# A change to a kernel

A Trainium2 kernel in raw Bass. Each change is traced through the code before it is run; then its result is given, and at the end why.

## The inputs

From the reference program:

~~~python
kernel_name = 'mk_adaln_attn_ffn_d2_seqx_r4_0f3c48'
~~~

The reference program's inputs, by name, type and shape:

~~~text
x: float32 [4, 512, 512]
fside_BxSxS_0: float32 [4, 512, 512]
cond_512: float32 [4, 128]
L0_cond_w: float32 [512]
L0_cond_u: float32 [512]
L0_attn_Wq: float32 [512, 512]
L0_attn_Wk: float32 [512, 512]
L0_attn_Wv: float32 [512, 512]
L0_attn_Wo: float32 [512, 512]
L0_attn_bo: float32 [512]
L0_cond2_w: float32 [512]
L0_cond2_u: float32 [512]
L0_ffn_rg_w: float32 [16, 512]
L0_ffn_ru_w: float32 [16, 512]
L0_ffn_extra_scale: float32 [16]
L0_ffn_extra_bias: float32 [16]
L0_ffn_Wg: float32 [16, 352, 512]
L0_ffn_Wu: float32 [16, 352, 512]
L0_ffn_Wd: float32 [16, 512, 352]
L0_ffn_Sg: float32 [704, 512]
L0_ffn_Su: float32 [704, 512]
L0_ffn_Sd: float32 [512, 704]
L1_cond_w: float32 [512]
L1_cond_u: float32 [512]
L1_attn_conv_w: float32 [512, 1, 4]
L1_attn_conv_b: float32 [512]
L1_attn_xproj_w: float32 [160, 512]
L1_attn_dtproj_w: float32 [512, 128]
L1_attn_dtproj_b: float32 [512]
L1_attn_A_log: float32 [512, 16]
L1_attn_D_skip: float32 [512]
L1_cond2_w: float32 [512]
L1_cond2_u: float32 [512]
L1_ffn_conv_w: float32 [512, 2]
L1_ffn_Wq: float32 [512, 256]
L1_ffn_Wk: float32 [512, 256]
L1_ffn_Wv: float32 [512, 512]
L1_ffn_Wg: float32 [512, 512]
L1_ffn_router_w: float32 [16, 32, 2]
L1_ffn_Wout: float32 [512, 512]
~~~

## The kernel

This version passes the check below. Parts that the changes do not touch are left out, as marked.

~~~python
from contextlib import ExitStack
import concourse.bass as bass
from concourse import mybir
F32 = mybir.dt.float32
I32 = mybir.dt.int32
U32 = mybir.dt.uint32
BF16 = mybir.dt.bfloat16
ALU = mybir.AluOpType
ACT = mybir.ActivationFunctionType
AX = mybir.AxisListType
ZERO = 1
P = 128
NB = 4
T = 512
C = 512
NC = C // P
NT = T // P
NK = NB * NC
NLAYER = 4
HEADS = 16
DH = C // HEADS
HG = P // DH
MASKED = -1.0e30
NS = 16
DTR = 128
EPS = 1e-5
E = 16
TOPK = 4
I = 352
# ... lines 30 to 32 left out
NBLK = NTOK * TOPK // P + E
# ... lines 34 to 40 left out
        self.eng, self.sem, self.base, self.n = eng, sem, 0, 0
# ... lines 42 to 45 left out
    def sync(self):
        self.eng.wait_ge(self.sem, ZERO + self.base + self.n)
    def enter(self, i, per_iteration):
        self.outer = (self.base, self.n, per_iteration)
        self.base, self.n = self.base + self.n + i * per_iteration, 0
    def leave(self, iterations):
        base, n, per = self.outer
        assert self.n == per, (self.n, per)
        self.base, self.n = base, n + per * iterations
def build(nc, io):
    ctx = ExitStack()
    with ctx:
        fresh = []
        def sem(name, stack=None):
            fresh.append((stack or ctx).enter_context(nc.semaphore(name)))
            return fresh[-1]
        def plain_sem(name):
            return ctx.enter_context(nc.semaphore(name))
# ... lines 64 to 70 left out
        def sb(name, shape, dt=F32, stack=None):
            return (stack or ctx).enter_context(nc.sbuf_tensor(name, shape, dt))
# ... lines 73 to 81 left out
        X = sb("X", [P, NK * T])
        ident = sb("ident", [P, P])
# ... lines 84 to 86 left out
        psum = [ctx.enter_context(nc.psum_tensor(f"bank{i}", [P, T], F32)) for i in range(8)]
        Xe = nc.dram_tensor("Xe_scratch", [NBLK * P, C], F32, kind="Internal").ap()
        Ye = nc.dram_tensor("Ye_scratch", [NBLK * P, C], F32, kind="Internal").ap()
        G_dram = nc.dram_tensor("G_scratch", [NLAYER * NK, P, T], F32, kind="Internal").ap()
# ... lines 91 to 120 left out
        def wkv_vector(dve, m, s, lk, own, euv_here=False):
# ... lines 122 to 263 left out
        attention(nc, io, {**locals(), "sem": stage_sem, "pair": lambda n: [stage_sem(n + "0"), stage_sem(n + "1")]})
# ... lines 265 to 269 left out
    sb, sem, pair, X, ident, psum, G_dram = (g[k] for k in ("sb", "sem", "pair", "X", "ident", "psum", "G_dram"))
# ... lines 271 to 287 left out
        gt = sb("gt", [P, NC * T], stack=st)
# ... lines 289 to 317 left out
        USES = 20 // 2
# ... lines 319 to 322 left out
                def load_g(k):
                    sp.dma_start(gt[:].rearrange("p (c t) -> p c t", c=NC),
                                 G_dram[k:k + NC].rearrange("c p t -> p c t")).then_inc(a_g, 16)
# ... lines 326 to 414 left out
                def row(b):
                    pe.wait_ge(a_r, ZERO + b + 1)
                    pe.wait_ge(a_w[0], ZERO + 16)
                    for tt in range(NT):
                        project(b, use_v[tt], lambda c: r[:, c, tt * P:tt * P + P], lambda c: wv[:, c, :])
                    for part in range(2):
                        pe.wait_ge(a_w[1 + part], ZERO + 16)
                        project_qk(b, 0, part)
                    for s in range(STEPS + 4):
                        if s < STEPS:
                            scores(b, s)
                        if 2 <= s < STEPS + 2:
                            transposes(b, s - 2)
                        if s >= 4:
                            context(b, s - 4)
                        if s % 16 == 7 and s > 16:
                            turn(b, s // 16 - 1)
                        if s % 16 in (8, 10) and s // 16 + 1 < NC:
                            project_qk(b, s // 16 + 1, s % 16 // 10)
                    turn(b, NC - 1)
                    use = use_t[NC - 1]
                    pe.wait_ge(a_pf[use % 2], ZERO + b * USES + use // 2 + 1)
                    pe.wait_ge(a_w[3], ZERO + 16)
                    for m in range(NC):
                        project(b, use_o[m], lambda c: wo[:, c, m * P:m * P + P], lambda c: cT[:, c, :])
# ... lines 440 to 444 left out
                def evict(b, use, out, scale=1.0):
                    act.wait_ge(a_pr[use % 2], ZERO + b * USES + use // 2 + 1)
                    act.activation(out, ps_p[use % 2][:], ACT.Copy, scale=scale).then_inc(a_pf[use % 2], 1)
# ... lines 448 to 459 left out
                def sigmoid(b):
                    act.activation(r[:].rearrange("p c t -> p (c t)"), X[:, bass.ds(b * NC * T, NC * T)], ACT.Sigmoid
                                   ).then_inc(a_sig, 1)
# ... lines 463 to 503 left out
                def gated(b):
                    dve.wait_ge(a_g, ZERO + b * 16 + 16)
                    dve.wait_ge(a_sig, ZERO + b + 1)
                    dve.tensor_tensor(r[:].rearrange("p c t -> p (c t)"), r[:].rearrange("p c t -> p (c t)"), gt[:],
                                      ALU.mult).then_inc(a_r, 1)
# ... lines 509 to 563 left out
def experts(nc, io, g):
    sb, sem, pair, X, ident, psum, G_dram = (g[k] for k in ("sb", "sem", "pair", "X", "ident", "psum", "G_dram"))
# ... lines 566 to 568 left out
    with ExitStack() as keep:
        endm = sb("endm", [P, E + WBUF], I32, stack=keep)
        slot = sb("slot", [P, NBLK], I32, stack=keep)
# ... lines 572 to 586 left out
        m_sc = g["plain_sem"]("m_sc")
# ... lines 588 to 591 left out
        b_w = g["plain_sem"]("b_w")
        g["start"]()
        with ExitStack() as st:
# ... lines 595 to 606 left out
            before = sb("before", [P, P], stack=st)
# ... lines 608 to 623 left out
            with nc.Block() as block:
                @block.sync
                def _(sp):
                    def load_g(b):
                        sp.dma_start(R[:, b * NC:b * NC + NC, :],
                                     G_dram[NK + b * NC:NK + b * NC + NC].rearrange("c p t -> p c t")
                                     ).then_inc(m_g[b], 16)
# ... lines 631 to 756 left out
                def _(dve):
# ... lines 758 to 770 left out
                    def add_shared(b):
                        for c in range(NC):
# ... lines 773 to 775 left out
                            dve.tensor_tensor(xk, xk, ps_y[p][:], ALU.add).then_inc(s_yf[p], 1)
# ... lines 777 to 801 left out
                    dve.tensor_scalar(flat["M"], flat["rank"], TOPK - 0.5, None, ALU.is_lt).then_inc(m_M, 1)
# ... lines 803 to 849 left out
        GW, DW = NC * I, len(IJ) * C
        UN = 4
        with ExitStack() as st:
# ... lines 853 to 862 left out
            ps_x, ps_g, ps_u, ps_h, ps_y = psum[0:2], psum[2:4], psum[4:6], psum[6], psum[7]
# ... lines 864 to 866 left out
            with nc.Block() as block:
                @block.sync
                def _(sp):
                    def load(n, m, p):
                        sp.wait_ge(b_tx[p], ZERO + m)
                        sp.dma_start(xg[p][:], Xe[bass.ds(n * P, P)]).then_inc(b_x[p], 16)
                    def store(n, p):
                        sp.wait_ge(b_ye, ZERO + n + 1)
                        sp.dma_start(Ye[bass.ds(n * P, P)], ys[p][:]).then_inc(b_st[p], 16)
# ... lines 876 to 902 left out
                    for p in range(2):
                        sp.wait_ge(b_st[p], ZERO + 16 * NBLK // 2)
                        sp.wait_ge(g["wk_store"][p], ZERO + 16 * 2 * NK)
                @block.gpsimd
                def _(pool):
                    def load(e, s, first=False):
                        if not first:
                            done = pool.value_load(endm[0:1, bass.ds(e, 1)], min_val=0, max_val=NBLK)
                            pool.wait_ge(b_y, ZERO + done)
# ... lines 912 to 930 left out
                def _(pe):
                    def turn_x(n, m, p):
                        pe.wait_ge(b_x[p], ZERO + m * 16 + 16)
                        pe.wait_ge(b_xt[p], ZERO + m)
                        for c in range(NC):
                            mm = pe.transpose(ps_x[p][:, c * P:c * P + P], xg[p][:, c * P:c * P + P], ident[:])
                        mm.then_inc(b_tx[p], 1)
                    def gate(n, m, p, par):
                        pe.wait_ge(b_xt[p], ZERO + m + 1)
                        pe.wait_ge(b_h[p], ZERO + m)
                        for c in range(NC):
                            mm = pe.matmul(ps_g[p][:, 0:I], xgT[p][:, c, :], wg[:, bass.ds(par * GW + c * I, I)],
                                           start=c == 0, stop=c == NC - 1)
                        mm.then_inc(b_gate[p], 1)
                    def up(n, m, p, par):
                        for c in range(NC):
                            mm = pe.matmul(ps_u[p][:, 0:I], xgT[p][:, c, :], wu[:, bass.ds(par * GW + c * I, I)],
                                           start=c == 0, stop=c == NC - 1)
                        mm.then_inc(b_gu[p], 1)
                    def turn_h(n, m, p):
                        pe.wait_ge(b_h[p], ZERO + m + 1)
                        pe.wait_ge(b_hte, ZERO + n)
                        for j, (at, w) in enumerate(IJ):
                            mm = pe.transpose(ps_h[0:w, j * P:j * P + P], h[p][:, at:at + w], ident[:])
                        mm.then_inc(b_ht, 1)
                    def down(n, m, p, par):
                        pe.wait_ge(b_hte, ZERO + n + 1)
                        pe.wait_ge(b_ye, ZERO + n)
                        for j, (at, w) in enumerate(IJ):
                            mm = pe.matmul(ps_y[:], hT[p][0:w, j, :], wd[0:w, bass.ds(par * DW + j * C, C)],
                                           start=j == 0, stop=j == len(IJ) - 1)
                        mm.then_inc(b_y, 1)
                    def slot_of(n):
                        return pe.value_load(slot[0:1, bass.ds(n, 1)], min_val=0, max_val=WBUF - 1)
                    def body(i, first=False, last=False):
                        par = None if first else slot_of(i * UN - 1)
                        for q in range(UN):
                            n, m, p = i * UN + q, i * 2 + q // 2, q % 2
                            before = (n - 1, m - 1 + p, 1 - p, par)
# ... lines 970 to 976 left out
                            if q < UN - 1 or not last:
                                turn_x(n + 1, m + p, 1 - p)
                            if q or not first:
                                down(*before)
                    turn_x(0, 0, 0)
                    body(0, first=True)
                    with pe.Fori(1, NBLK // UN - 1) as i:
                        body(i)
                    body(NBLK // UN - 1, last=True)
# ... lines 986 to 988 left out
                def _(act):
                    def evict_x(n, m, p):
                        act.wait_ge(b_tx[p], ZERO + m + 1)
                        act.activation(xgT[p][:].rearrange("p c t -> p (c t)"), ps_x[p][:], ACT.Copy
                                       ).then_inc(b_xt[p], 1)
                    def evict_y(n, m, p):
                        act.wait_ge(b_y, ZERO + n + 1)
                        act.wait_ge(b_st[p], ZERO + m * 16)
                        act.activation(ys[p][:], ps_y[:], ACT.Copy).then_inc(b_ye, 1)
                    def body(i, tiles, first=False, last=False):
                        for q in range(UN):
# ... lines 1000 to 1002 left out
                            if q < UN - 1 or not last:
# ... lines 1004 to 1010 left out
                    with act.Fori(1, WITH) as i:
                        body(i, True)
                    with act.Fori(WITH, NBLK // UN - 1) as i:
                        body(i, False)
                    body(NBLK // UN - 1, False, last=True)
                    evict_y(NBLK - 1, NBLK // 2 - 1, 1)
                @block.vector
                def _(dve):
# ... lines 1019 to 1038 left out
                            dve.wait_ge(b_gu[p], ZERO + m + 1)
                            dve.tensor_tensor(h[p][:], sl[p][:], ps_u[p][:, 0:I], ALU.mult).then_inc(b_h[p], 1)
                            if tiles:
                                for _ in range(5):
                                    next(tile)
                    body(0, True, first=True)
                    for start, stop, tiles in ((1, WITH, True), (WITH, NBLK // UN - 1, False)):
                        with dve.Fori(start, stop) as i:
                            own.enter(i - start, UN + (2 * (g["WKV_OWN"] + 1) if tiles else 0))
                            body(i, tiles)
                            own.leave(stop - start)
                    body(NBLK // UN - 1, False)
                    evict_h(NBLK - 1, NBLK // 2 - 1, 1)
# ... lines 1052 to 1142 stand in the diff
                        pool.wait_ge(d_done[p], ZERO + t // NT)
                    for k in range(TOPK):
                        pool.indirect_dma_start(
# ... lines 1146 to 1163 stand in the diff
                    b, tt = t // NT, t % NT
                    pe.wait_ge(d_y[tt], 16 * TOPK * (b + 1))
                    pe.wait_ge(d_dg[tt], ZERO + TOPK * (b + 1))
                    if tt == 0 and b:
                        pe.wait_ge(d_x, ZERO + b * NC)
                    for c in range(NC):
                        for k in range(TOPK):
# ... lines 1171 to 1381 stand in the diff
                        dve.wait_ge(d_done[p], ZERO + b)
                    for k in range(TOPK):
# ... lines 1384 to 1401 stand in the diff
    L = NB
    DK = C // 2
    HK, HV = DK // HEADS, C // HEADS
    f_in, f_g, f_sig, f_r, f_cv, f_xs, f_own, f_o, f_std, f_sc, f_d, f_st, f_var, f_out = (
        sem(n) for n in ("f_in", "f_g", "f_sig", "f_r", "f_cv", "f_xs", "f_own", "f_o", "f_std", "f_sc", "f_d",
                         "f_st", "f_var", "f_out"))
    f_p, f_pf = ([sem(f"{n}{j}") for j in range(4)] for n in ("f_p", "f_pf"))
    f_wt = [sem(f"f_wt{j}") for j in range(4)]
    f_t, f_te, f_w = (pair(n) for n in ("f_t", "f_te", "f_w"))
    g["start"]()
    with ExitStack() as st:
        wqk, wv, wg, wo = (sb(f"f_w{n}", [P, NC, C], stack=st) for n in ("qk", "v", "g", "o"))
        gt = sb("f_gt", [P, NK, P], stack=st)
        r = sb("f_rt", [P, NK, P], stack=st)
        cv = sb("f_conv", [P, NK, P], stack=st)
        xs = sb("f_xst", [P, NK, P], stack=st)
# ... lines 1418 to 1426 left out
        xo = sb("f_xo", [P, NK, P], stack=st)
        cs = sb("f_cs", [P, 2, L, HK // 2], stack=st)
        taps = sb("f_taps", [P, NC, 2], stack=st)
# ... lines 1430 to 1436 left out
        ps_p, ps_t, ps_w = psum[0:4], psum[4:6], psum[6:8]
        JT = T // P
        with nc.Block() as block:
            @block.sync
            def _(sp):
                sp.dma_start(taps[:], io["ftaps"]).then_inc(f_in, 16)
                sp.dma_start(cs[:].rearrange("p a l d -> p (a l d)"), io["cs"].to_broadcast([P, 2 * L * HK // 2])
                             ).then_inc(f_in, 16)
                sp.dma_start(rr[:].rearrange("p a c -> p (a c)"), io["fr"].to_broadcast([P, 2 * C])).then_inc(f_in, 16)
                def load(t):
                    if t:
                        sp.wait_ge(f_r, ZERO + t)
                    sp.dma_start(gt[:], G_dram[3 * NK:4 * NK].rearrange("k p t -> p k t")[:, :, t * P:t * P + P]
                                 ).then_inc(f_g, 16)
                load(0)
                for i, (w, n) in enumerate(((wqk, "Wqk"), (wv, "fWv"), (wg, "fWg"), (wo, "fWout"))):
                    sp.dma_start(w[:], io[n].rearrange("(c p) n -> p c n", p=P)).then_inc(f_wt[i], 16)
                load(1)
                for t in range(JT):
# ... lines 1456 to 1458 left out
                    sp.dma_start(io["out"].rearrange("k p t -> p k t")[:, :, t * P:t * P + P], xo[:]
# ... lines 1460 to 1462 left out
            def _(pe):
                def project(t):
                    pe.wait_ge(f_xs, ZERO + t + 1)
                    for l in range(L):
                        for j, w in enumerate((wqk, wv, wg)):
# ... lines 1468 to 1472 left out
                            for c in range(NC):
                                mm = pe.matmul(ps_p[use % 4][:], xs[:, l * NC + c, :], w[:, c, :],
                                               start=c == 0, stop=c == NC - 1)
                            mm.then_inc(f_p[use % 4], 1)
                def output(t):
                    pe.wait_ge(f_o, ZERO + t + 1)
                    for l in range(L):
                        if t or l >= 2:
                            pe.wait_ge(f_te[l % 2], ZERO + t * 2 + l // 2)
                        for c in range(NC):
                            mm = pe.transpose(ps_t[l % 2][:, c * P:c * P + P], o[:, l, c * P:c * P + P], ident[:])
                        mm.then_inc(f_t[l % 2], 1)
                    for p in range(2):
                        pe.wait_ge(f_te[p], ZERO + t * 2 + 2)
                    for m in range(NC):
                        if t or m >= 2:
                            pe.wait_ge(f_out, ZERO + t * NC + m - 1)
                        for c in range(NC):
                            mm = pe.matmul(ps_w[m % 2][:], wo[:, c, m * P:m * P + P], oT[:, c, :],
                                           start=c == 0, stop=c == NC - 1)
                        mm.then_inc(f_w[m % 2], 1)
# ... lines 1494 to 1500 left out
            def _(act):
                def sigmoid(t):
                    if t:
                        act.wait_ge(f_cv, ZERO + t * 2 * NC)
                    act.activation(r[:], X[:].rearrange("p (k t) -> p k t", k=NK)[:, :, t * P:t * P + P], ACT.Sigmoid
                                   ).then_inc(f_sig, 1)
# ... lines 1507 to 1509 left out
                def evict(t, use):
                    l, j = use // 3, use % 3
                    act.wait_ge(f_p[use % 4], ZERO + t * 3 + use // 4 + 1)
                    if use == 0 and t >= 2:
                        act.wait_ge(f_o, ZERO + t - 1)
                    ps = ps_p[use % 4]
                    if j == 0:
                        act.activation(qk[t % 2][:, l, 0:DK], ps[:, 0:DK], ACT.Silu)
                        ins = act.activation(qk[t % 2][:, l, DK:], ps[:, DK:], ACT.Copy)
                    elif j == 1:
                        ins = act.activation(v[t % 2][:, l, :], ps[:], ACT.Copy)
                    else:
                        ins = act.activation(gate[t % 2][:, l, :], ps[:], ACT.Silu)
                    ins.then_inc(f_pf[use % 4], 1)
# ... lines 1524 to 1529 left out
                for t in range(JT):
                    for use in range(3 * L):
# ... lines 1532 to 1535 left out
                        if use == 5:
                            act.wait_ge(f_d, ZERO + t * 2 + 1)
                            act.activation(tiny["sc_"][:], tiny["ad"][:], ACT.Sigmoid).then_inc(f_sc, 1)
# ... lines 1539 to 1547 left out
                    for l in range(L):
                        act.wait_ge(f_t[l % 2], ZERO + t * 2 + l // 2 + 1)
                        act.activation(oT[:, :, l * P:l * P + P], ps_t[l % 2][:].rearrange("p (c t) -> p c t", c=NC),
                                       ACT.Copy).then_inc(f_te[l % 2], 1)
# ... lines 1552 to 1554 left out
            def _(dve):
# ... lines 1556 to 1564 left out
                def convolve(t):
                    dve.wait_ge(f_g, ZERO + t * 16 + 16)
                    dve.wait_ge(f_sig, ZERO + t + 1)
                    dve.tensor_tensor(r[:], r[:], gt[:], ALU.mult).then_inc(f_r, 1)
                    if t:
                        dve.wait_ge(f_xs, ZERO + t)
                    dve.wait_ge(f_r, ZERO + t + 1)
                    for c in range(NC):
                        dve.tensor_scalar(cv[:, c::NC, :], r[:, c::NC, :], taps[:, c, 1:2], None, ALU.mult
                                          ).then_inc(f_cv, 1)
                    dve.wait_ge(f_cv, ZERO + t * 2 * NC + NC)
                    for c in range(NC):
                        dve.scalar_tensor_tensor(cv[:, NC + c::NC, :], r[:, c:NK - NC:NC, :], taps[:, c, 0:1],
                                                 cv[:, NC + c::NC, :], ALU.mult, ALU.add).then_inc(f_cv, 1)
                def add(t, m):
                    dve.wait_ge(f_w[m % 2], ZERO + t * 2 + m // 2 + 1)
                    if m == 0 and t:
                        dve.wait_ge(f_st, ZERO + t * 16)
                    dve.tensor_tensor(xo[:, m::NC, :],
                                      X[:].rearrange("p (k t) -> p k t", k=NK)[:, m::NC, t * P:t * P + P],
                                      ps_w[m % 2][:].rearrange("p (l t) -> p l t", l=L), ALU.add).then_inc(f_out, 1)
# ... lines 1586 to 1706 left out
    io = {k: nc.dram_tensor("in_" + k, a.shape, mybir.dt.from_np(a.dtype), kind="ExternalInput").ap()
          for k, a in arrays.items()}
# ... lines 1709 to 1712 left out
~~~

## The check

Each version is built for the chip and then run in the instruction-level simulator with its race detector on. The run must end, and the outputs must be finite and agree with the reference within bounds. A version can fail by a data race, a semaphore race, a deadlock, NaN or inf, wrong values, a read of memory that it has not written, or a refusal by the build. The simulator fills memory that was never written with NaN and refuses most reads of bytes that still belong to an earlier tile. The race detector takes semaphore waits and drains, with what follows from them, as order. Queue order serves between TensorE's matmuls and transposes, except in the row-tile case below; on another engine it does not order a compute instruction's write after an earlier compute instruction's read, whatever the distance. It also counts as data races, when nothing orders them, two engines on one PSUM bank and 32-partition quadrant, reads included; two matmuls from different row tiles of one tiling mode into one bank and quadrant; and two Pool instructions in which different Q7 cores both read or both write the same 16 partitions, the cores being counted from each operand's start partition. A wait on an engine's compute instruction covers its earlier compute instructions. Most reads of SBUF or PSUM bytes last written under another tensor's name are refused, padding included.

## Change 1, to the kernel above

~~~diff
--- before.py
+++ after.py
@@ -1052,91 +1052,78 @@
                     g["own_after_blocks"] = own.n
 def state_space(nc, io, g):
     sb, sem, pair, X, ident, psum, G_dram = (g[k] for k in ("sb", "sem", "pair", "X", "ident", "psum", "G_dram"))
-    BC_dram = nc.dram_tensor("BC_scratch", [2 * NS, T], F32, kind="Internal").ap()
+    C_dram = nc.dram_tensor("C_scratch", [NS, T], F32, kind="Internal").ap()
     RING = 4
     TAPS = 4
-    ON_PE = 2
-    v_in, v_c, v_g, v_sig, v_r, v_u, v_x, v_dt, v_bc0, v_bcs0, v_bc, v_dl, v_abs, v_ln, v_du = (
-        sem(n) for n in ("v_in", "v_c", "v_g", "v_sig", "v_r", "v_u", "v_x", "v_dt", "v_bc0", "v_bcs0", "v_bc", "v_dl", "v_abs",
-                         "v_ln", "v_du"))
+    PAD = TAPS - 1
+    ALL = NB * NS
+    W_CONV, W_DT, W_DL, W_BC, USES = 0, NC, NC + 1, 2 * NC + 1, 2 * NC + 2
+    v_in, v_c, v_sig, v_r, v_u, v_x, v_bc, v_cst, v_du, v_dl, v_a, v_dg = (
+        sem(n) for n in ("v_in", "v_c", "v_sig", "v_r", "v_u", "v_x", "v_bc", "v_cst", "v_du", "v_dl", "v_a", "v_dg"))
+    v_g = [sem(f"v_g{b}") for b in range(NB)]
+    v_w, v_wf, v_soft, v_ln = (sem(n) for n in ("v_w", "v_wf", "v_soft", "v_ln"))
+    v_b, v_db = sem("v_b"), sem("v_db")
     v_ring = [sem(f"v_ring{j}") for j in range(RING)]
-    v_da, v_h, v_hc, v_y, v_out, v_a = (sem(n) for n in ("v_da", "v_h", "v_hc", "v_y", "v_out", "v_a"))
+    v_da, v_h, v_hc, v_y, v_out = (sem(n) for n in ("v_da", "v_h", "v_hc", "v_y", "v_out"))
     v_own = sem("v_own")
-    v_cv, v_uu, v_dg = (sem(n) for n in ("v_cv", "v_uu", "v_dg"))
-    v_bcs = g["plain_sem"]("v_bcs")
     d_dg, d_done = ([sem(f"{n}{j}") for j in range(NT)] for n in ("d_dg", "d_done"))
     d_y = [g["plain_sem"](f"d_y{j}") for j in range(NT)]
     d_x = sem("d_x")
     posk, wkk, Ye = g["posk"], g["wkk"], g["Ye"]
     g["start"]()
     with ExitStack() as st:
-        gt = sb("v_gt", [P, NC, T], stack=st)
+        R = sb("v_R", [P, NK, PAD + T], stack=st)
         sig = sb("v_sigx", [P, NC, T], stack=st)
-        r = sb("v_r", [P, NC, TAPS - 1 + T], stack=st)
         u = sb("v_u", [P, NC, T], stack=st)
         du = sb("v_dut", [P, NC, T], stack=st)
-        delta = sb("v_delta", [P, NC, T], stack=st)
-        soft = sb("v_soft", [P, NC, T], stack=st)
-        relu = sb("v_relu", [P, NC, T], stack=st)
+        delta = [sb(f"v_delta{j}", [P, NC, T], stack=st) for j in range(2)]
+        soft = [sb(f"v_soft{j}", [P, T], stack=st) for j in range(2)]
+        relu = [sb(f"v_relu{j}", [P, T], stack=st) for j in range(2)]
         dtT = sb("v_dtT", [P, T], stack=st)
-        bcT = sb("v_bcT", [2 * NS, T], stack=st)
-        ring = [sb(f"v_bc{j}", [P, 2, T], stack=st) for j in range(RING)]
-        dA, dBu, h, hC = ([sb(f"v_{n}{s}", [P, NC, T], stack=st) for s in range(2)] for n in ("dA", "dBu", "h", "hC"))
+        bcT = sb("v_bcT", [P, T], stack=st)
+        ring = [sb(f"v_c{j}", [P, T], stack=st) for j in range(RING)]
+        dA, h, hC = ([sb(f"v_{n}{s}", [P, NC, T], stack=st) for s in range(2)] for n in ("dA", "h", "hC"))
         xw = sb("v_xw", [P, NC, DTR + 2 * NS], stack=st)
         dw = sb("v_dw", [P, C], stack=st)
         taps = sb("v_taps", [P, NC, TAPS], stack=st)
         cvec = sb("v_cvec", [P, 3, NC], stack=st)
-        diag = sb("v_diag", [P, ON_PE, TAPS, P], stack=st)
+        diag = sb("v_diag", [P, NC, TAPS, P], stack=st)
         ddiag = sb("v_ddiag", [P, NC, P], stack=st)
         alog = sb("v_alog", [P, NC, NS], stack=st)
         aexp = sb("v_aexp", [P, NC, NS], stack=st)
         A = sb("v_A", [P, NC, NS], stack=st)
-        ps_y, ps_dt, ps_bc, ps_dl = psum[0:4], psum[4], psum[5], psum[6:8]
-        yk = [[a[:, k, :] for k in range(TOPK)] for a in (*h, *dBu)]
+        ps_y, ps_w, ps_b, ps_d = psum[0:4], psum[4], psum[5], psum[6:8]
+        yk = [[a[:, k, :] for k in range(TOPK)] for a in (*h, *hC)]
         dg = [[dA[j % 2][:, j // 2, k * P:(k + 1) * P] for k in range(TOPK)] for j in range(NT)]
         with nc.Block() as block:
             @block.sync
             def _(sp):
+                sp.dma_start(taps[:], io["taps"]).then_inc(v_in, 16)
+                sp.dma_start(cvec[:], io["cvec"]).then_inc(v_in, 16)
                 sp.dma_start(xw[:], io["xprojT"].rearrange("(c p) n -> p c n", p=P)).then_inc(v_in, 16)
                 sp.dma_start(dw[:], io["dtprojT"]).then_inc(v_in, 16)
-                sp.dma_start(taps[:], io["taps"]).then_inc(v_in, 16)
-                sp.dma_start(cvec[:], io["cvec"]).then_inc(v_in, 16)
                 sp.dma_start(alog[:], io["alog"]).then_inc(v_in, 16)
-                def load_g(b, first=False):
-                    if not first:
-                        sp.wait_ge(v_r, ZERO + b)
-                    sp.dma_start(gt[:], G_dram[bass.ds(b * NC + 2 * NK, NC)].rearrange("c p t -> p c t")
-                                 ).then_inc(v_g, 16)
-                def store_bc(b):
-                    sp.wait_ge(v_bc, ZERO + b * (NS // RING) * 16)
-                    for slot in v_ring:
-                        sp.wait_ge(slot, ZERO + b * (NS // RING) * 16)
-                    sp.dma_start(BC_dram, bcT[:]).then_inc(v_bcs, 16)
-                def row(after, first=False, last=False):
-                    if not last:
-                        load_g(after)
-                    b = after - 1
+                for b in range(NB):
+                    sp.dma_start(R[:, b * NC:b * NC + NC, PAD:],
+                                 G_dram[2 * NK + b * NC:2 * NK + b * NC + NC].rearrange("c p t -> p c t")
+                                 ).then_inc(v_g[b], 16)
+                for b in range(NB):
+                    sp.wait_ge(v_bc, ZERO + b + 1)
+                    if b:
+                        for slot in v_ring:
+                            sp.wait_ge(slot, ZERO + b * (NS // RING) * 16)
+                    sp.dma_start(C_dram, bcT[NS:2 * NS, :]).then_inc(v_cst, 16)
+                    sp.wait_ge(v_cst, ZERO + b * 16 + 16)
                     for n in range(NS):
-                        if n >= RING or not first:
-                            sp.wait_ge(v_hc, ZERO + b * NS + (n + 1 - RING))
-                        if n == 0 and not first:
-                            sp.wait_ge(v_bcs, b * 16)
-                        sp.dma_start(ring[n % RING][:],
-                                     BC_dram.rearrange("(a n) t -> n a t", a=2)[n:n + 1].to_broadcast([P, 2, T])
+                        m = b * NS + n
+                        if m >= RING:
+                            sp.wait_ge(v_hc, ZERO + m + 1 - RING)
+                        sp.dma_start(ring[n % RING][:], C_dram[n:n + 1].to_broadcast([P, T])
                                      ).then_inc(v_ring[n % RING], 16)
-                    if not last:
-                        store_bc(after)
-                load_g(0, first=True)
-                sp.wait_ge(v_bc0, ZERO + 1)
-                sp.dma_start(BC_dram, bcT[:]).then_inc(v_bcs0, 16)
-                sp.wait_ge(v_bcs0, ZERO + 16)
-                row(1, first=True)
-                with sp.Fori(2, NB) as after:
-                    row(after)
-                row(NB, last=True)
             @block.gpsimd
             def _(pool):
-                pool.memset(r[:, :, 0:TAPS - 1], 0.0).then_inc(v_c, 1)
+                pool.memset(R[:, :, 0:PAD], 0.0).then_inc(v_c, 1)
+                pool.memset(bcT[:], 0.0).then_inc(v_c, 1)
                 for t in range(TT):
                     p = t % NT
                     if t >= NT:
@@ -1146,18 +1133,14 @@
                             out=yk[p][k], out_offset=None, in_=Ye,
                             in_offset=bass.IndirectOffsetOnAxis(ap=posk[:, t, k:k + 1], axis=0),
                             bounds_check=NBLK * P - 1, oob_is_err=False).then_inc(d_y[p], 16)
-                def row(b, first=False):
-                    for n in range(NS):
-                        p = n % 2
-                        pool.wait_ge(v_ring[n % RING], ZERO + (b * (NS // RING) + n // RING) * 16 + 16)
-                        if n >= 2 or not first:
-                            pool.wait_ge(v_y, ZERO + b * NS + n - 1)
-                        pool.wait_ge(v_h, ZERO + b * NS + n + 1)
-                        pool.tensor_tensor(hC[p][:], h[p][:], ring[n % RING][:, 1:2, :].to_broadcast([P, NC, T]),
-                                           ALU.mult).then_inc(v_hc, 1)
-                row(0, first=True)
-                with pool.Fori(1, NB) as b:
-                    row(b)
+                for m in range(ALL):
+                    pool.wait_ge(v_ring[m % RING], ZERO + m // RING * 16 + 16)
+                    if m >= 2:
+                        pool.wait_ge(v_y, ZERO + m - 1)
+                    pool.wait_ge(v_h, ZERO + m + 1)
+                    pool.tensor_tensor(hC[m % 2][:], h[m % 2][:],
+                                       ring[m % RING][:].rearrange("p (o t) -> p o t", o=1).to_broadcast([P, NC, T]),
+                                       ALU.mult).then_inc(v_hc, 1)
             @block.tensor
             def _(pe):
                 def combine(t):
@@ -1171,211 +1154,221 @@
                             mm = pe.matmul(ps_y[c][:, tt * P:tt * P + P], yk[tt][k][:, c * P:c * P + P], dg[tt][k],
                                            start=k == 0, stop=k == TOPK - 1)
                     mm.then_inc(d_done[tt], 1)
-                def convolve(b, c, first=False):
-                    pe.wait_ge(v_r, ZERO + b + 1)
-                    if not first:
-                        pe.wait_ge(v_abs, ZERO + b * NC)
+                def before(b, use):
+                    pe.wait_ge(v_wf, ZERO + b * USES + use)
+                def convolve(b, c):
+                    before(b, W_CONV + c)
+                    if c == 0:
+                        pe.wait_ge(v_r, ZERO + b + 1)
                     for j in range(TAPS):
-                        mm = pe.matmul(ps_dl[c % 2][:], diag[:, c, j, :], r[:, c, j:j + T],
+                        mm = pe.matmul(ps_w[:], diag[:, c, j, :], R[:, b * NC + c, j:j + T],
                                        start=j == 0, stop=j == TAPS - 1)
-                    mm.then_inc(v_cv, 1)
-                def project_bc(b, first=False):
+                    mm.then_inc(v_w, 1)
+                def project_dt(b):
+                    before(b, W_DT)
                     pe.wait_ge(v_u, ZERO + b * NC + NC)
-                    if not first:
-                        pe.wait_ge(v_x, ZERO + b * 2)
                     for c in range(NC):
-                        pe.matmul(ps_bc[0:2 * NS, :], xw[:, c, DTR:], u[:, c, :], start=c == 0, stop=c == NC - 1)
-                def project_dt(b):
+                        mm = pe.matmul(ps_w[:], xw[:, c, 0:DTR], u[:, c, :], start=c == 0, stop=c == NC - 1)
+                    mm.then_inc(v_w, 1)
+                def delta_of(b, c):
+                    before(b, W_DL + c)
+                    pe.wait_ge(v_x, ZERO + b + 1)
+                    pe.matmul(ps_w[:], dw[:, c * P:c * P + P], dtT[:], start=True, stop=True).then_inc(v_w, 1)
+                def project_bc(b):
+                    before(b, W_BC)
                     for c in range(NC):
-                        mm = pe.matmul(ps_dt[:], xw[:, c, 0:DTR], u[:, c, :], start=c == 0, stop=c == NC - 1)
-                    mm.then_inc(v_dt, 1)
-                def delta_of(b, c):
-                    pe.wait_ge(v_x, ZERO + b * 2 + 2)
-                    if c >= 2:
-                        pe.wait_ge(v_abs, ZERO + b * NC + (c - 1))
-                    pe.matmul(ps_dl[c % 2][:], dw[:, c * P:c * P + P], dtT[:], start=True, stop=True
-                              ).then_inc(v_dl, 1)
-                def row(b, first=False, last=False):
-                    if first:
-                        pe.wait_ge(d_x, ZERO + NB * NC)
-                    else:
-                        pe.wait_ge(v_out, ZERO + b * NC)
-                    for c in range(NC):
-                        pe.matmul(ps_y[c][:], ddiag[:, c, :], u[:, c, :], start=True, stop=False,
-                                  skip_group_check=True)
+                        mm = pe.matmul(ps_w[0:2 * NS, :], xw[:, c, DTR:], u[:, c, :], start=c == 0, stop=c == NC - 1)
+                    mm.then_inc(v_w, 1)
+                def spread(m):
+                    pe.wait_ge(v_bc, ZERO + m // NS + 1)
+                    if m:
+                        pe.wait_ge(v_db, ZERO + m)
+                    n = m % NS
+                    pe.matmul(ps_b[:], ident[:, n:n + 1].to_broadcast([P, P]), bcT[:], start=True, stop=True
+                              ).then_inc(v_b, 1)
+                def row(b):
                     for n in range(NS):
-                        pe.wait_ge(v_hc, ZERO + b * NS + n + 1)
+                        m = b * NS + n
+                        if m + 2 < ALL:
+                            spread(m + 2)
+                        if n == 0:
+                            if b:
+                                pe.wait_ge(v_out, ZERO + b * NC)
+                            else:
+                                pe.wait_ge(d_x, ZERO + NB * NC)
+                            for c in range(NC):
+                                pe.matmul(ps_y[c][:], ddiag[:, c, :], u[:, c, :], start=True, stop=False,
+                                          skip_group_check=True)
+                        pe.wait_ge(v_hc, ZERO + m + 1)
                         for c in range(NC):
-                            mm = pe.matmul(ps_y[c][:], ident[:], hC[n % 2][:, c, :], start=False, stop=n == NS - 1,
+                            mm = pe.matmul(ps_y[c][:], ident[:], hC[m % 2][:, c, :], start=False, stop=n == NS - 1,
                                            skip_group_check=True)
                         mm.then_inc(v_y, 1)
-                        if not last:
-                            if n in (1, 3):
-                                convolve(b + 1, n // 2)
+                        if b + 1 < NB:
+                            if 1 <= n < 1 + NC:
+                                convolve(b + 1, n - 1)
                             elif n == 5:
+                                project_dt(b + 1)
+                            elif 6 <= n < 6 + NC:
+                                delta_of(b + 1, n - 6)
+                            elif n == 12:
                                 project_bc(b + 1)
-                            elif n == 6:
-                                project_dt(b + 1)
-                            elif n in (8, 9):
-                                for c in range(2):
-                                    delta_of(b + 1, (n - 8) * 2 + c)
                 pe.wait_ge(v_in, ZERO + 80)
-                pe.wait_ge(v_dg, ZERO + ON_PE * TAPS + NC)
+                pe.wait_ge(v_dg, ZERO + NC * TAPS + NC)
                 for t in range(TT):
                     combine(t)
-                    if t in (6, 7):
-                        convolve(0, t - 6, first=True)
-                    elif t == 8:
-                        project_bc(0, first=True)
-                    elif t == 9:
+                    if 9 <= t < 9 + NC:
+                        convolve(0, t - 9)
+                    elif t == 13:
                         project_dt(0)
-                    elif t in (10, 11):
-                        for c in range(2):
-                            delta_of(0, (t - 10) * 2 + c)
-                row(0, first=True)
-                with pe.Fori(1, NB - 1) as b:
+                for c in range(NC):
+                    delta_of(0, c)
+                pe.wait_ge(v_c, ZERO + 2)
+                project_bc(0)
+                spread(0)
+                spread(1)
+                for b in range(NB):
                     row(b)
-                row(NB - 1, last=True)
             @block.scalar
             def _(act):
-                soft_flat = soft[:].rearrange("p c t -> p (c t)")
                 def sigmoid(b):
-                    act.activation(sig[:].rearrange("p c t -> p (c t)"), X[:, bass.ds(b * NC * T, NC * T)], ACT.Sigmoid
+                    act.wait_ge(d_x, ZERO + b * NC + NC)
+                    if b:
+                        act.wait_ge(v_r, ZERO + b)
+                    act.activation(sig[:].rearrange("p c t -> p (c t)"), X[:, b * NC * T:(b + 1) * NC * T], ACT.Sigmoid
                                    ).then_inc(v_sig, 1)
                 def convolved(b, c):
-                    act.wait_ge(v_cv, ZERO + b * ON_PE + c + 1)
-                    if c == 0 and b is not 0:
-                        act.wait_ge(v_uu, ZERO + b)
-                    act.activation(u[:, c, :], ps_dl[c % 2][:], ACT.Identity, bias=cvec[:, 0, c:c + 1]).then_inc(v_u, 1)
-                def evict(b, first=False):
-                    act.wait_ge(v_dt, ZERO + b + 1)
-                    ins = act.activation(bcT[:], ps_bc[0:2 * NS, :], ACT.Copy)
-                    if first:
-                        ins.then_inc(v_bc0, 1)
-                    else:
-                        ins.then_inc(v_bc, NS // RING * 16)
-                    act.activation(dtT[:], ps_dt[:], ACT.Copy).then_inc(v_x, 2)
-                def absolute(b, c):
-                    act.wait_ge(v_dl, ZERO + b * NC + c + 1)
-                    act.activation(relu[:, c, :], ps_dl[c % 2][:], ACT.Relu, bias=cvec[:, 1, c:c + 1])
-                    act.activation(soft[:, c, :], ps_dl[c % 2][:], ACT.Abs, bias=cvec[:, 1, c:c + 1]).then_inc(v_abs, 1)
-                def softplus(b):
-                    act.wait_ge(v_abs, ZERO + b * NC + NC)
-                    act.activation(soft_flat, soft_flat, ACT.Exp, scale=-1.0).then_inc(v_ln, 1)
-                    act.wait_ge(v_ln, ZERO + b * 2 + 1)
-                    act.activation(soft_flat, soft_flat, ACT.Ln, bias=1.0).then_inc(v_ln, 1)
-                def row(b, first=False, last=False):
-                    act.wait_ge(v_du, ZERO + b + 1)
+                    act.wait_ge(v_w, ZERO + b * USES + W_CONV + c + 1)
+                    if c == 0 and b:
+                        act.wait_ge(v_du, ZERO + b)
+                    act.activation(u[:, c, :], ps_w[:], ACT.Identity, bias=cvec[:, 0, c:c + 1]).then_inc(v_u, 1)
+                    act.sem_inc(v_wf, 1)
+                def low_rank(b):
+                    act.wait_ge(v_w, ZERO + b * USES + W_DT + 1)
+                    act.activation(dtT[:], ps_w[:], ACT.Copy).then_inc(v_x, 1)
+                def softplus(b, c):
+                    i = b * NC + c
+                    act.wait_ge(v_w, ZERO + b * USES + W_DL + c + 1)
+                    if i >= 2:
+                        act.wait_ge(v_dl, ZERO + i - 1)
+                    act.activation(soft[c % 2][:], ps_w[:], ACT.Abs, bias=cvec[:, 1, c:c + 1]).then_inc(v_soft, 1)
+                    act.activation(relu[c % 2][:], ps_w[:], ACT.Relu, bias=cvec[:, 1, c:c + 1]).then_inc(v_soft, 1)
+                    act.wait_ge(v_soft, ZERO + i * 3 + 2)
+                    act.activation(soft[c % 2][:], soft[c % 2][:], ACT.Exp, scale=-1.0).then_inc(v_soft, 1)
+                    act.wait_ge(v_soft, ZERO + i * 3 + 3)
+                    act.activation(ps_w[:], soft[c % 2][:], ACT.Ln, bias=1.0).then_inc(v_ln, 1)
+                def input_output(b):
+                    act.wait_ge(v_w, ZERO + b * USES + W_BC + 1)
+                    if b:
+                        act.wait_ge(v_b, ZERO + b * NS)
+                        act.wait_ge(v_cst, ZERO + b * 16)
+                    act.activation(bcT[0:2 * NS, :], ps_w[0:2 * NS, :], ACT.Copy).then_inc(v_bc, 1)
+                def row(b):
+                    act.wait_ge(v_dl, ZERO + b * NC + NC)
                     for n in range(NS):
-                        if n >= 2 or not first:
-                            act.wait_ge(v_h, ZERO + b * NS + n - 1)
+                        m = b * NS + n
+                        if m >= 2:
+                            act.wait_ge(v_h, ZERO + m - 1)
                         for c in range(NC):
-                            ins = act.activation(dA[n % 2][:, c, :], delta[:, c, :], ACT.Exp, scale=A[:, c, n:n + 1])
+                            ins = act.activation(dA[m % 2][:, c, :], delta[b % 2][:, c, :], ACT.Exp,
+                                                 scale=A[:, c, n:n + 1])
                         ins.then_inc(v_da, 1)
-                        if not last:
-                            if n == 0:
-                                sigmoid(b + 1)
-                            elif n in (5, 6):
-                                convolved(b + 1, n - 5)
-                            elif n == 9:
-                                evict(b + 1)
-                            elif n in (11, 12):
-                                for c in range(2):
-                                    absolute(b + 1, (n - 11) * 2 + c)
-                            elif n == 13:
-                                softplus(b + 1)
-                act.wait_ge(d_x, ZERO + NC)
-                sigmoid(0)
+                        if b + 1 < NB:
+                            if 3 <= n < 3 + NC:
+                                convolved(b + 1, n - 3)
+                            elif n == 7:
+                                low_rank(b + 1)
+                            elif 8 <= n < 8 + NC:
+                                softplus(b + 1, n - 8)
+                            elif n == 15:
+                                input_output(b + 1)
                 act.wait_ge(v_in, ZERO + 80)
                 act.activation(aexp[:], alog[:], ACT.Exp).then_inc(v_a, 1)
                 act.wait_ge(v_a, ZERO + 1)
                 act.activation(A[:], aexp[:], ACT.Copy, scale=-1.0).then_inc(v_a, 1)
                 act.wait_ge(v_a, ZERO + 2)
-                for c in range(ON_PE):
+                for b in range(NB - 2):
+                    sigmoid(b)
+                for c in range(NC):
                     convolved(0, c)
-                evict(0, first=True)
+                low_rank(0)
+                sigmoid(NB - 2)
                 for c in range(NC):
-                    absolute(0, c)
-                softplus(0)
-                row(0, first=True)
-                with act.Fori(1, NB - 1) as b:
+                    softplus(0, c)
+                sigmoid(NB - 1)
+                act.wait_ge(v_c, ZERO + 2)
+                input_output(0)
+                for b in range(NB):
                     row(b)
-                row(NB - 1, last=True)
             @block.vector
             def _(dve):
                 own = Steps(dve, v_own)
+                def row_of(b, c):
+                    return X[:, (b * NC + c) * T:(b * NC + c + 1) * T]
+                def add(b):
+                    for done in d_done:
+                        dve.wait_ge(done, ZERO + b + 1)
+                    for c in range(NC):
+                        dve.tensor_tensor(row_of(b, c), row_of(b, c), ps_y[c][:], ALU.add).then_inc(d_x, 1)
                 def gated(b):
-                    dve.wait_ge(v_g, ZERO + b * 16 + 16)
+                    x = R[:, b * NC:b * NC + NC, PAD:]
+                    dve.wait_ge(v_g[b], ZERO + 16)
                     dve.wait_ge(v_sig, ZERO + b + 1)
-                    dve.tensor_tensor(r[:, :, TAPS - 1:], sig[:], gt[:], ALU.mult).then_inc(v_r, 1)
-                def tap(b, j, first=False):
-                    if j == 0:
-                        dve.wait_ge(v_r, ZERO + b + 1)
-                        if not first:
-                            dve.wait_ge(v_y, ZERO + (b - 1) * NS + 1)
-                    own.sync()
-                    for c in range(ON_PE, NC):
-                        w, src = taps[:, c, j:j + 1], r[:, c, j:j + T]
-                        if j == 0:
-                            ins = dve.tensor_scalar(u[:, c, :], src, w, cvec[:, 0, c:c + 1], ALU.mult, ALU.add)
-                        else:
-                            ins = dve.scalar_tensor_tensor(u[:, c, :], src, w, u[:, c, :], ALU.mult, ALU.add)
-                        if j < TAPS - 1:
-                            own(ins)
-                        else:
-                            ins.then_inc(v_u, 1)
-                def row_of(b, c):
-                    return X[:, bass.ds((b * NC + c) * T, T)]
+                    dve.tensor_tensor(x, x, sig[:], ALU.mult).then_inc(v_r, 1)
+                def delta_of(b, c):
+                    dve.wait_ge(v_ln, ZERO + b * NC + c + 1)
+                    if c == 0 and b >= 2:
+                        dve.wait_ge(v_da, ZERO + (b - 1) * NS)
+                    dve.tensor_tensor(delta[b % 2][:, c, :], relu[c % 2][:], ps_w[:], ALU.add).then_inc(v_dl, 1)
+                    dve.sem_inc(v_wf, 1)
                 def take(b):
                     dve.wait_ge(v_y, ZERO + b * NS + NS)
                     for c in range(NC):
                         dve.tensor_tensor(row_of(b, c), row_of(b, c), ps_y[c][:], ALU.add).then_inc(v_out, 1)
-                def row(b, first=False, last=False):
-                    if not first:
-                        dve.wait_ge(v_da, ZERO + b * NS)
+                def scan(m, c):
+                    return dve.tensor_tensor_scan(h[m % 2][:, c, :], dA[m % 2][:, c, :], ps_d[c % 2][:], 0.0,
+                                                  ALU.mult, ALU.add)
+                def inject(m, c):
+                    return dve.tensor_tensor(ps_d[c % 2][:], du[:, c, :], ps_b[:], ALU.mult)
+                def row(b):
                     dve.wait_ge(v_u, ZERO + b * NC + NC)
-                    dve.wait_ge(v_ln, ZERO + b * 2 + 2)
-                    dve.tensor_tensor(delta[:], relu[:], soft[:], ALU.add).then_inc(v_du, 1)
+                    dve.wait_ge(v_dl, ZERO + b * NC + NC)
+                    own.sync()
+                    dve.tensor_tensor(du[:], delta[b % 2][:], u[:], ALU.mult).then_inc(v_du, 1)
                     dve.wait_ge(v_du, ZERO + b + 1)
-                    own.sync()
-                    dve.tensor_tensor(du[:], delta[:], u[:], ALU.mult).then_inc(v_uu, 1)
-                    dve.wait_ge(v_uu, ZERO + b + 1)
                     for n in range(NS):
-                        p = n % 2
+                        m = b * NS + n
+                        dve.wait_ge(v_b, ZERO + m + 1)
+                        if m:
+                            dve.wait_ge(v_h, ZERO + m)
+                        own(inject(m, 0))
+                        own(inject(m, 1))
+                        dve.wait_ge(v_da, ZERO + m + 1)
+                        if m >= 2:
+                            dve.wait_ge(v_hc, ZERO + m - 1)
                         own.sync()
-                        dve.wait_ge(v_ring[n % RING], ZERO + (b * (NS // RING) + n // RING) * 16 + 16)
-                        own(dve.tensor_tensor(dBu[p][:], du[:], ring[n % RING][:, 0:1, :].to_broadcast([P, NC, T]),
-                                              ALU.mult))
+                        own(scan(m, 0))
                         own.sync()
-                        dve.wait_ge(v_da, ZERO + b * NS + n + 1)
-                        if n >= 2 or not first:
-                            dve.wait_ge(v_hc, ZERO + b * NS + n - 1)
-                        for c in range(NC):
-                            ins = dve.tensor_tensor_scan(h[p][:, c, :], dA[p][:, c, :], dBu[p][:, c, :], 0.0,
-                                                         ALU.mult, ALU.add)
-                            if c < NC - 1:
-                                own(ins)
-                        ins.then_inc(v_h, 1)
-                        if n == 1 and not first:
+                        own(inject(m, 2))
+                        own(scan(m, 1))
+                        own.sync()
+                        inject(m, 3).then_inc(v_db, 1)
+                        own(scan(m, 2))
+                        dve.wait_ge(v_db, ZERO + m + 1)
+                        own.sync()
+                        scan(m, 3).then_inc(v_h, 1)
+                        if n == 1 and b:
                             take(b - 1)
-                        if not last:
-                            if n == 1:
-                                gated(b + 1)
-                            elif 2 <= n < 2 + TAPS:
-                                tap(b + 1, n - 2)
+                        if b + 1 < NB and 8 <= n < 8 + NC:
+                            delta_of(b + 1, n - 8)
                 dve.wait_ge(v_in, ZERO + 80)
                 dve.wait_ge(v_c, ZERO + 1)
-                for c in range(ON_PE):
+                for c in range(NC):
                     for j in range(TAPS):
                         dve.tensor_scalar(diag[:, c, j, :], ident[:], taps[:, c, j:j + 1], None, ALU.mult
                                           ).then_inc(v_dg, 1)
                 for c in range(NC):
                     dve.tensor_scalar(ddiag[:, c, :], ident[:], cvec[:, 2, c:c + 1], None, ALU.mult).then_inc(v_dg, 1)
-                def add(b):
-                    for done in d_done:
-                        dve.wait_ge(done, ZERO + b + 1)
-                    for c in range(NC):
-                        dve.tensor_tensor(row_of(b, c), row_of(b, c), ps_y[c][:], ALU.add).then_inc(d_x, 1)
                 for t in range(TT):
                     p, b = t % NT, t // NT
                     if b:
@@ -1384,18 +1377,15 @@
                         dve.tensor_scalar(dg[p][k], ident[:], wkk[:, t, k:k + 1], None, ALU.mult).then_inc(d_dg[p], 1)
                     if t % NT == NT - 1 and b:
                         add(b - 1)
-                    if t == 2 * NT - 1:
-                        gated(0)
-                        for j in range(TAPS):
-                            tap(0, j, first=True)
+                    if t % NT == 0 and b >= 2:
+                        gated(b - 2)
+                gated(NB - 2)
                 add(NB - 1)
-                row(0, first=True)
-                with dve.Fori(1, NB - 1) as b:
-                    own.enter(b - 1, NS * NC + (TAPS - 1) * (NC - ON_PE))
+                for c in range(NC):
+                    delta_of(0, c)
+                gated(NB - 1)
+                for b in range(NB):
                     row(b)
-                    own.leave(NB - 2)
-                row(NB - 1, last=True)
-                own.sync()
                 take(NB - 1)
 def linear_attention(nc, io, g):
     sb, sem, pair, X, ident, psum, G_dram = (g[k] for k in ("sb", "sem", "pair", "X", "ident", "psum", "G_dram"))
~~~

### Trace

1. Hunks in order.
- Names: `BC_dram` becomes `C_dram`. New constants give `USES` = 10, with `W_CONV` 0, `W_DT` 4, `W_DL` 5 and `W_BC` 9. New semaphores include `v_w`, `v_wf`, `v_soft`, `v_b`, `v_db` and a list `v_g`.
- Buffers: `R` holds all 16 rows plus padding; `delta`, `soft` and `relu` become pairs; `bcT` has 128 partitions; `ring` carries C only; `dBu` goes. Bank 4 is `ps_w`, bank 5 `ps_b`, banks 6 and 7 `ps_d`.
- Sync: loads of `R`, store of C, broadcasts into `ring`. All loops are unrolled.
- Pool: memsets of the padding and of `bcT`; `hC` products over m = 0..63.
- Tensor: everything small goes through `ps_w`, guarded by `before`; `spread` copies one B row to all partitions.
- Scalar: `convolved`, `low_rank`, `softplus`, `input_output`.
- Vector: `gated`, `delta_of`, `inject` into PSUM and `scan` out of it; `add` moved.

2. Space. New large buffers per partition: `R` 16·515·4 = 32960 bytes, `sig`/`u`/`du` 24 KiB, `delta` 16, `soft` and `relu` 8, `dtT` and `bcT` 4, `ring` 8, `dA`/`h`/`hC` 48, `diag` 8. The removed set had eight 8 KiB buffers, a 16 KiB ring and 64 KiB of pairs. The stage shrinks slightly, so no refusal for space arises here.

3. Are the new operands legal? `inject` reads `du` (SBUF) and `ps_b` (PSUM) and writes fp32 PSUM; `scan` reads `dA` (SBUF) and `ps_d` (PSUM). The Trainium skill's PSUM page allows VectorE one tensor input from PSUM, and 4-byte writes; both hold. `act.activation(ps_w[:], soft...)` is an fp32 ScalarE write, also allowed. `spread` uses `ident[:, n:n+1].to_broadcast([P, P])` as stationary operand, giving row n of `bcT` on every partition. Pool's memsets and products touch only `hC`, `h`, `ring`, `R` and `bcT`, all in SBUF.

4. Is `bcT` fully written before `spread` reads 128 partitions? The second Pool memset raises `v_c` to 2, and both PE and ACT wait `ZERO + 2` before `project_bc(0)` and `input_output(0)`. `spread` then waits `v_bc`. Rows 32..127 are zero. That closes it.

5. The `ps_d` handover, m = 0: `inject` 0 and 1, `own.sync()`, `scan(0,0)`, sync, `inject(0,2)` over bank 6, `scan(0,1)`, sync, `inject(0,3)` over bank 7, `scan(0,2)`, wait `v_db`, sync, `scan(0,3)`. Every rewrite of a bank follows a wait on its scan. At m = 1, `dve.wait_ge(v_h, ZERO + m)` covers `scan(0,3)` and what precedes it. `spread(m)` waits `v_db >= ZERO + m`, set by the fourth `inject`, so `ps_b` is free by then.

6. The combine phase, with TT taken as 16. DVE does `add(0)` at t = 7, `gated(0)` at t = 8, `add(1)` at t = 11, `gated(1)` at t = 12, `add(2)` at t = 15. Does PE stall before its convolutions? `combine(8)` waits `d_x >= ZERO + 8`, met by `add(1)`, which needs `d_done` 2, from combines through t = 7. ACT's `sigmoid(1)` needs `d_x` 8 and `v_r` 1, both available. `combine(12)` needs `d_x` 12 from `add(2)`, which needs `combine(11)`. No cycle there; `convolve(0, 0..3)` can run at t = 9..12.

7. Now the counter for `ps_w`. PE waits `pe.wait_ge(v_wf, ZERO + b * USES + use)`. Every use therefore expects one increment from each earlier use, ten per row. The increments in the printed code are:
- `convolved`: `act.sem_inc(v_wf, 1)`, four per row.
- DVE `delta_of`: `dve.sem_inc(v_wf, 1)`, four per row.
- `low_rank`: only `.then_inc(v_x, 1)`; no `v_wf`.
- `input_output`: only `.then_inc(v_bc, 1)`; no `v_wf`.
Eight against ten.

8. Run row 0. `convolve(0,0)` waits 0 increments; `convolve(0,1..3)` wait 1, 2, 3, supplied by `convolved`. `project_dt(0)` at t = 13 waits 4, supplied by `convolved(0,3)`, and `v_u` 4. It raises `v_w` to 5, and `low_rank(0)` copies to `dtT`, raising `v_x` to 1 and leaving `v_wf` at 4. PE finishes combines 14 and 15 and reaches `delta_of(0, 0)`: `before(0, W_DL)` waits `v_wf >= ZERO + 5`. The value is ZERO + 4.

9. Can a later increment lift it? The next one in code order is DVE `delta_of(0,0)`, which waits `v_ln >= ZERO + 1`. That comes from `softplus(0,0)`, which waits `v_w >= ZERO + W_DL + 1`, six. The sixth `v_w` is the very matmul PE is blocked before. `convolved(1, c)` lies in ACT's `row(0)`, behind all four `softplus(0, c)`. So PE waits on DVE, DVE on ACT, ACT on PE. The stage's semaphores are declared in this function and its whole block stands in the diff and the kernel printed above, so no other writer of `v_wf` is in it. `v_x` is waited separately and does not stand in for the count.

10. A second question: is `act.sem_inc(v_wf, 1)` after `act.activation(...)` a completion signal for the read of `ps_w`? The Trainium skill's PSUM page warns that an increment on a sequencer-only instruction can fire while the preceding engine work is in flight. `convolve(0,1)` relies on it alone at c = 0 to 1, with no wait on `v_u`. If this builder's `sem_inc` is of that kind, PE could overwrite bank 4 while ACT reads it. The check, however, lets a wait on an engine's instruction cover its earlier ones, and how `sem_inc` is issued is not shown. This is possible rather than certain.

11. Remaining places. `store` of C waits `v_bc` and the ring broadcasts of the previous row; `input_output` waits `v_b` and `v_cst` before rewriting `bcT`. `dtT` of row b + 1 is rewritten after row b's `delta_of` has been consumed through `v_dl`. `u` is rewritten after `v_du`, while the `ddiag` matmuls that read `u` precede PE's `v_y` and the next `convolve`. Nothing else turns up that is met before step 8.

12. Weighing. The missing two increments stop the first row on every schedule: `delta_of(0,0)` on PE can never pass its wait. The possible bank race of step 10 would come earlier in time but depends on an unshown property. The forecast is a hang, with the bank race as second choice.

Verdict before the run: it deadlocks (chance of passing: 3 in 100).

### Result

The version failed with a data race.

~~~text
PsumBankConflict: PSUM bank conflict (core 0): PE WRITE(bank4) and the earlier Activation READ(bank4) both use PSUM bank 4, partitions 0-31, and nothing orders them: the earlier instruction is Activation instruction #1062 and engine PE is only synchronized with Activation instructions through #1060.
Prior Instruction I-9242 : ACT Activation wait:S[v_w]>=2 out=[dt.float32@v_u_set:[[2048, 128], [1, 512]]] in=[dt.float32@bank4_set:[[512, 128], [1, 512]], dt.float32@v_cvec_set:[[12, 128], [1, 1]], 1, 0] func=ActivationFunctionType.Identity  update:S[v_u]++1
Current Instruction I-8437 :  PE Matmult wait:S[v_wf]>=2 out=[dt.float32@bank4_set:[[512, 128], [1, 512]]] in=[dt.float32@v_R_set+515:[[8240, 128], [1, 512]], dt.float32@v_diag_set+512:[[2048, 128], [1, 128]]] start_tensor_calc=True stop_tensor_calc=False tile_size=(128, 128) tile_position=(0, 0) 
~~~

## Trying a fix

Step 10 found this: `convolve(0, 1)` (PE, `S[v_wf]>=2`) overwrites bank 4 while `convolved(0, 0)`, Activation #1062, is ordered only through #1060. A repair must release `ps_w` on its readers' completion: `v_u`, `v_x`, `v_dl`, `v_bc`. That also ends step 7's shortfall and `delta_of`'s like `sem_inc`.

~~~diff
--- before.py
+++ after.py
@@ -1062,5 +1062,5 @@
         sem(n) for n in ("v_in", "v_c", "v_sig", "v_r", "v_u", "v_x", "v_bc", "v_cst", "v_du", "v_dl", "v_a", "v_dg"))
     v_g = [sem(f"v_g{b}") for b in range(NB)]
-    v_w, v_wf, v_soft, v_ln = (sem(n) for n in ("v_w", "v_wf", "v_soft", "v_ln"))
+    v_w, v_soft, v_ln = (sem(n) for n in ("v_w", "v_soft", "v_ln"))
     v_b, v_db = sem("v_b"), sem("v_db")
     v_ring = [sem(f"v_ring{j}") for j in range(RING)]
@@ -1155,9 +1155,10 @@
                                            start=k == 0, stop=k == TOPK - 1)
                     mm.then_inc(d_done[tt], 1)
-                def before(b, use):
-                    pe.wait_ge(v_wf, ZERO + b * USES + use)
                 def convolve(b, c):
-                    before(b, W_CONV + c)
-                    if c == 0:
+                    if c:
+                        pe.wait_ge(v_u, ZERO + b * NC + c)
+                    else:
+                        if b:
+                            pe.wait_ge(v_bc, ZERO + b)
                         pe.wait_ge(v_r, ZERO + b + 1)
                     for j in range(TAPS):
@@ -1166,5 +1167,4 @@
                     mm.then_inc(v_w, 1)
                 def project_dt(b):
-                    before(b, W_DT)
                     pe.wait_ge(v_u, ZERO + b * NC + NC)
                     for c in range(NC):
@@ -1172,9 +1172,10 @@
                     mm.then_inc(v_w, 1)
                 def delta_of(b, c):
-                    before(b, W_DL + c)
+                    if c:
+                        pe.wait_ge(v_dl, ZERO + b * NC + c)
                     pe.wait_ge(v_x, ZERO + b + 1)
                     pe.matmul(ps_w[:], dw[:, c * P:c * P + P], dtT[:], start=True, stop=True).then_inc(v_w, 1)
                 def project_bc(b):
-                    before(b, W_BC)
+                    pe.wait_ge(v_dl, ZERO + b * NC + NC)
                     for c in range(NC):
                         mm = pe.matmul(ps_w[0:2 * NS, :], xw[:, c, DTR:], u[:, c, :], start=c == 0, stop=c == NC - 1)
@@ -1243,5 +1244,4 @@
                         act.wait_ge(v_du, ZERO + b)
                     act.activation(u[:, c, :], ps_w[:], ACT.Identity, bias=cvec[:, 0, c:c + 1]).then_inc(v_u, 1)
-                    act.sem_inc(v_wf, 1)
                 def low_rank(b):
                     act.wait_ge(v_w, ZERO + b * USES + W_DT + 1)
@@ -1321,5 +1321,4 @@
                         dve.wait_ge(v_da, ZERO + (b - 1) * NS)
                     dve.tensor_tensor(delta[b % 2][:, c, :], relu[c % 2][:], ps_w[:], ALU.add).then_inc(v_dl, 1)
-                    dve.sem_inc(v_wf, 1)
                 def take(b):
                     dve.wait_ge(v_y, ZERO + b * NS + NS)
~~~

Each reuse of `ps_w` now waits for the preceding reader's own completion. `v_dl` also covers ScalarE's reads and `Ln` write, through `v_ln`. No wait counts `v_wf`, so the eight-against-ten deadlock goes too. The risk is a new cycle: PE at n = 7 waits for DVE's `delta_of` at n = 8, but `spread` for m = 8 was issued at n = 6, so DVE can proceed. Later faults, hidden until now, remain possible; a pass is likely. Chance of passing: 85 in 100.

The patched version passed the check.

The run confirms that completion waits on `v_u`, `v_x`, `v_dl` and `v_bc` let the stage end with right values; the patched version was not run on a chip. The patch cures the fault and gives up only the counter `v_wf`. The `v_bc` wait adds no order: an earlier `spread` already waits for that count. No hunk was run alone, and the check reported no other fault.

## Why change 1 failed

The deciding rule is on the Trainium skill's PSUM page: sem ops run on the sequencer, which waits for earlier instructions to be dispatched, not finished. An increment that signals completion must sit on the producing engine instruction, on a later compute instruction of that engine, or on a drain, unless the engine has waited for that completion or drained before it. Before the change the waits on `v_abs` and `v_x` rested on increments attached to ScalarE's own reads of the banks.

The same page says a TensorE write against a ScalarE read of one bank and quadrant raises an error and can give wrong data, so a run on the chip could go wrong too (not run).

The trace in hindsight. Step 10 found the very pair, then let it go with "how `sem_inc` is issued is not shown". The page cited in that step lists sem ops among sequencer-only instructions. The clause "A wait on an engine's compute instruction covers its earlier compute instructions" was offered as a possible cover, though `sem_inc` is not an engine instruction. The line `act.sem_inc(v_wf, 1)`, unattached to the activation before it, was enough to decide.

Step 12 noted that the race would come earlier, yet ranked it second as merely possible.

The count in steps 7 to 9 holds on the printed lines: `delta_of(0, 0)` needs `v_wf` at ZERO + 5 and only four increments precede it. The hang is thus a second real fault, hidden by the earlier race and not run. Step 12 blames two missing increments, but at that wait only `low_rank`'s is missing: `input_output(0)` comes later.

To carry over. When a change hands memory to another engine by a stand-alone `sem_inc` after a compute instruction that reads or writes it, check whether some wait rests on an increment attached to that instruction, to a later compute instruction of the same engine, or to a drain after it; a sequencer increment does not prove that the access has finished, unless its engine has waited for that completion or drained before it.
